# A change to a kernel

A Trainium2 kernel in Tile for eight cores. Each change is traced through the code before it is run; then its result is given, and at the end why.

## The inputs

From the reference program:

~~~python
kernel_name = 'mk_xattn_ffn_d1_seqx_r2_340537'
~~~

The reference program's inputs, by name, type and shape, before any split over the cores:

~~~text
x: bfloat16 [8, 512, 2048]
ctx_4096: bfloat16 [8, 512, 2048]
L0_ffn_W: bfloat16 [2048, 2048]
L0_ffn_bias: bfloat16 [2048]
L0_ffn_A: bfloat16 [16, 16, 2048]
L0_ffn_Bf: bfloat16 [16, 2048, 16]
L0_ffn_coeffs: bfloat16 [16]
L0_ffn_scales: bfloat16 [16]
~~~

## The kernel

This version passes the check below.

~~~python
import numpy as np
import concourse.bass as bass
import concourse.tile as tile
from concourse import mybir
from concourse.libnrt import (
    PhysicalAddress,
    get_dma_mask_from_physical,
    logical_to_physical_core_id,
)
BF = mybir.dt.bfloat16
FH = mybir.dt.float16
F32 = mybir.dt.float32
OP = mybir.AluOpType
ACT = mybir.ActivationFunctionType
ENG = mybir.EngineType
GROUPS = [list(range(8))]
P = 128
CORES = ("core_a", "core_b", "hbm")
def input_shard_spec():
    return {
        "x": (CORES, None, None),
        "ctx_4096": (CORES, None, None),
        "L0_ffn_W": (CORES, None),
        "L0_ffn_Bf": (None, CORES, None),
    }
def _bases():
    s = 1 / np.sqrt(512.0)
    ks = np.concatenate([[256], np.arange(1, 256)])[None, :]
    cyc, odd = 2 * np.pi * ks / 512, 2 * np.pi * (2 * np.arange(256)[None, :] + 1) / 1024
    j = np.arange(256)[:, None]
    h = np.where(j == 0, 0.5, 1.0)
    FC, FS, NC, NS = (s * f(w * (j - 255.5)) for w in (cyc, odd) for f in (np.cos, np.sin))
    KC, KS, KN, KM = (s * f(w * j) * h for w in (cyc, odd) for f in (np.cos, np.sin))
    FC[:, 0] = 0
    KS[:, 0] = 0
    dc = np.zeros((256, 128))
    dc[:, 0] = h[:, 0] / 1024
    last = np.zeros((128, 128))
    last[0, 0] = 0.5
    wr = np.where(ks.T == 256, 1.0, 2.0)
    t = np.arange(256)[None, :] + 0.5
    IC, IS = wr * np.cos(cyc.T * t), -wr * np.sin(cyc.T * t)
    IC[0] = 0
    HC, HS = np.cos(odd.T * t), -np.sin(odd.T * t)
    fold = lambda m: m.reshape(2, 128, -1).transpose(1, 0, 2).reshape(128, -1)
    fwd = np.concatenate([fold(m) for m in (FC, FS, KC, KS, dc)] + [last] + [fold(m) for m in (KN, KM, NC, NS)], 1)
    inv = np.concatenate([fold(m) for m in (IC, IS, IC / 2, IS / 2, HC, HS)], 1)
    eye = np.eye(128)
    eyes = np.concatenate([eye, eye, eye, -eye], 1)
    return (a.astype(np.float16) for a in (fwd, inv, eyes))
def kernel(tc, ins, outs):
    nc = tc.nc
    x, ctx = ins["x"], ins["ctx_4096"]
    W, A, Bf = ins["L0_ffn_W"], ins["L0_ffn_A"], ins["L0_ffn_Bf"]
    out = outs[0]
    fwd_np, inv_np, eyes_np = _bases()
    fwd_d = nc.inline_tensor(fwd_np, name="fwd_basis")
    inv_d = nc.inline_tensor(inv_np, name="inv_basis")
    eyes_d = nc.inline_tensor(eyes_np, name="eyes")
    NFW = fwd_np.shape[1]
    flip_d = nc.dram_tensor("flip", [256, 2048], FH)
    land = nc.dram_tensor("land", [3, 7, P * 1024], BF)
    from contextlib import ExitStack
    with ExitStack() as es:
        pool = lambda name, bufs=1, **k: es.enter_context(tc.sbuf_pool(name=name, bufs=bufs, **k))
        const = pool("const")
        keep = pool("keep")
        small = pool("small", 4)
        mids = ExitStack()
        mpool = lambda name, bufs: mids.enter_context(tc.sbuf_pool(name=name, bufs=bufs))
        mid, dbl, tri, quad = mpool("mid", 1), mpool("dbl", 2), mpool("tri", 3), mpool("quad", 4)
        ps = es.enter_context(tc.psum_pool(name="ps", bufs=2))
        xt = keep.tile([P, 4, 2048], BF, name="xt")
        x2 = xt[:].bitcast(FH)
        wall = keep.tile([P, 8, 16, 256], FH, name="wall")
        wmine = keep.tile([P, 16, 256], FH, name="wmine")
        fwd = const.tile([P, NFW], FH, name="fwd")
        inv = const.tile([P, 6, 2, 256], FH, name="inv")
        eyes = const.tile([P, 512], FH, name="eyes")
        vl = const.tile([P, 2048], BF, name="vl")
        eyeb = const.tile([P, P], BF, name="eyeb")
        bt = const.tile([P, 2, 256], FH, name="bt")
        eps = const.tile([P, 1], F32, name="eps")
        junk = const.tile([P, 1], F32, name="junk")
        avg = const.tile([P, P], FH, name="avg")
        xi = const.tile([P, 2], mybir.dt.int32, name="xi")
        ki = const.tile([P, 2, 4], mybir.dt.int32, name="ki")
        ones = const.tile([1, P], FH, name="ones")
        yi = const.tile([P, 2], mybir.dt.int32, name="yi")
        mv1 = const.tile([P, 4, 2], F32, name="mv1")
        rs1 = const.tile([P, 4], F32, name="rs1")
        wa = wall[:, 0:2].rearrange("p a j o -> p (a j o)").bitcast(BF).rearrange("p (i d) -> p i d", i=4)
        mrow = wall[:, 3, 0, :]
        jk = wall[:, 2, 0:8].rearrange("p j o -> p (j o)")
        tt, ts = nc.vector.tensor_tensor, nc.vector.tensor_scalar
        at = bass.IndirectOffsetOnAxis
        order, first_order = ExitStack(), ExitStack()
        order.enter_context(tc.manual_schedule(engines={ENG.PE, ENG.Activation, ENG.DVE}))
        first_order.enter_context(tc.manual_schedule(engines={ENG.Pool, ENG.SP}))
        nc.vector.memset(eps[:], 1e-5)
        nc.vector.memset(avg[:], -1 / 2048.0)
        nc.vector.memset(ones[:], 1.0)
        nc.scalar.activation(junk[:], eps[:], ACT.Sqrt)
        nc.gpsimd.iota(xi[:], pattern=[[-P, 2]], base=511, channel_multiplier=-1)
        for j in range(2):
            nc.sync.dma_start(out=xt[:, j, :], in_=x[0, j * P : (j + 1) * P, :])
            last_x = nc.gpsimd.indirect_dma_start(out=xt[:, 2 + j, :], out_offset=None, in_=x[0], in_offset=at(ap=xi[:, j : j + 1], axis=0))
        nc.gpsimd.iota(ki[:], pattern=[[-P * 4, 2], [1, 4]], base=1020, channel_multiplier=-4)
        nc.gpsimd.iota(yi[:], pattern=[[-P, 2]], base=255, channel_multiplier=-1)
        kts = []
        def load_ctx(c):
            kt = dbl.tile([P, 4, 512], BF, name="kt")
            first = nc.sync.dma_start(out=kt[:, 0:2, :], in_=ctx[0, 255:511, c * 512 : (c + 1) * 512].rearrange("(j p) f -> p j f", p=P))
            for j in range(2):
                nc.gpsimd.indirect_dma_start(
                    out=kt[:, 2 + j, :],
                    out_offset=None,
                    in_=ctx[0].rearrange("r (c f) -> (r c) f", c=4),
                    in_offset=at(ap=ki[:, j, c : c + 1], axis=0),
                )
            nc.sync.dma_start(out=vl[:, c * 512 : (c + 1) * 512], in_=ctx[0, 511, c * 512 : (c + 1) * 512].partition_broadcast(P))
            kts.append(kt)
            return first
        load_ctx(0)
        nc.gpsimd.dma_start(out=fwd[:, 0:2432], in_=fwd_d[:, 0:2432])
        nc.gpsimd.dma_start(out=inv[:, 0:2], in_=inv_d[:, 0:1024].rearrange("p (m t f) -> p m t f", m=2, t=2))
        tc.add_manual_dep(
            load_ctx(1).ins,
            last_x.ins.name,
            mybir.DependencyInfo(mybir.DependencyClass.Sync, mybir.DependencyReason.DATA),
            reason="x first",
        )
        nc.gpsimd.dma_start(out=fwd[:, 2432:NFW], in_=fwd_d[:, 2432:NFW])
        bfl = wall[:, 3, 2:4, :].bitcast(BF)
        cw = small.tile([P, 2, 2], BF, name="cw", bufs=1)
        wv = small.tile([P, 2], F32, name="wv", bufs=1)
        def load_weights():
            nc.sync.dma_start(out=eyes[:], in_=eyes_d[:, :])
            nc.sync.dma_start(out=wa[:, 0:2, :], in_=W[:, :].rearrange("(h p) d -> p h d", p=P))
            for h in range(2):
                nc.sync.dma_start(
                    out=bfl[:, h, :].rearrange("p (e r) -> p e r", e=16),
                    in_=Bf[:, h * P : (h + 1) * P, :].rearrange("e o r -> o e r"),
                )
                for i, nm in enumerate(("L0_ffn_coeffs", "L0_ffn_scales")):
                    src = ins[nm][h * 8 : (h + 1) * 8].unsqueeze(1).unsqueeze(2).to_broadcast([8, 16, 1])
                    nc.sync.dma_start(out=cw[:, h, i : i + 1], in_=src)
            nc.sync.dma_start(out=wa[:, 2:4, :], in_=A[:, :, :].rearrange("e r d -> (e r) d").rearrange("(h p) d -> p h d", p=P))
            nc.sync.dma_start(out=inv[:, 2:6], in_=inv_d[:, 1024:3072].rearrange("p (m t f) -> p m t f", m=4, t=2))
        FC, FS, KC, KS, KN, KM, NC, NS = range(8)
        fb = lambda m, t, f: fwd[:, m * 512 + (m >= 4) * 384 + t * 256 + f * P :][:, 0:P]
        IC, IS, GC, GS, HC, HS = range(6)
        vl2 = vl[:].bitcast(FH)
        def dft(dst, m, src, extra=(), tag="a"):
            if tag == "a":
                pt = ps.tile([P, 2, 512], F32, name="dftps", tag="a")
                out = [pt[:, 0, :], pt[:, 1, :]]
            else:
                out = [ps.tile([P, 512], F32, name="dftps1", tag=tag)[:] for _ in range(2)]
            for f in range(2):
                mms = [(fb(m, t, f), src[:, t, :]) for t in range(2)] + (list(extra) if f == 0 else [])
                for i, (a, b) in enumerate(mms):
                    nc.tensor.matmul(out[f], lhsT=a, rhs=b, start=(i == 0), stop=(i == len(mms) - 1))
                if tag != "a":
                    nc.scalar.copy(dst[:, f, :], out[f])
            if tag == "a":
                nc.scalar.copy(dst, pt[:])
        KF, K, QF, Q, S = ([None] * 4 for _ in range(5))
        def k_fold(c, eng, parts=range(3)):
            cs = slice(c * 512, (c + 1) * 512)
            kt = kts[c]
            if 0 in parts:
                KF[c] = dbl.tile([P, 2, 512], FH, name="ke"), kt[:, 0:2, :].bitcast(FH)
            ke, ko = KF[c]
            if 0 in parts:
                eng.tensor_tensor(out=ke[:], in0=kt[:, 0:2, :], in1=kt[:, 2:4, :], op=OP.add)
            if 1 in parts:
                eng.tensor_tensor(out=ko, in0=kt[:, 0:2, :], in1=kt[:, 2:4, :], op=OP.subtract)
            if 2 in parts:
                eng.tensor_tensor(out=ke[:], in0=ke[:], in1=vl2[:, cs].unsqueeze(1).to_broadcast([P, 2, 512]), op=OP.subtract)
        def k_cyc(c, parts=(0, 1)):
            ke, ko = KF[c]
            if 0 in parts:
                K[c] = tri.tile([P, 4, 512], FH, name="kc"), tri.tile([P, 4, 512], FH, name="ks")
                dft(K[c][0][:, 0:2], KC, ke)
            if 1 in parts:
                const_part = [(fwd[:, 2048 + t * P : 2176 + t * P], ke[:, t, :]) for t in range(2)]
                const_part.append((fwd[0:1, 2304:2432], vl2[0:1, c * 512 : (c + 1) * 512]))
                dft(K[c][1][:, 0:2], KS, ko, const_part)
        def k_odd(c):
            (ke, ko), (kc, ks) = KF[c], K[c]
            dft(kc[:, 2:4], KN, ke)
            dft(ks[:, 2:4], KM, ko)
        def q_fold(c, eng=nc.vector):
            cs = slice(c * 512, (c + 1) * 512)
            xn = dbl.tile([P, 4, 512], FH, name="xn")
            qe = dbl.tile([P, 2, 512], FH, name="qe")
            QF[c] = qe, xn[:, 0:2, :]
            for j in range(4):
                ts(out=xn[:, j, :], in0=xt[:, j, cs], scalar1=mv1[:, j, 0:1], scalar2=rs1[:, j : j + 1], op0=OP.subtract, op1=OP.mult)
            eng.tensor_tensor(out=qe[:], in0=xn[:, 0:2, :], in1=xn[:, 2:4, :], op=OP.add)
            eng.tensor_tensor(out=xn[:, 0:2, :], in0=xn[:, 0:2, :], in1=xn[:, 2:4, :], op=OP.subtract)
        def q_dft(c):
            qe, qo = QF[c]
            Q[c] = qc, qs = mid.tile([P, 2, 512], FH, name="qc"), mid.tile([P, 2, 512], FH, name="qs")
            dft(qc[:], FC, qe)
            dft(qs[:], FS, qo)
        def cross(c):
            (qc, qs), (kc, ks) = Q[c], K[c]
            S[c] = s = mid.tile([P, 2, 2, 512], FH, name="S")
            tt(out=s[:, 0], in0=qc[:], in1=kc[:, 0:2], op=OP.mult)
            tt(out=s[:, 1], in0=qc[:], in1=ks[:, 0:2], op=OP.mult)
            tt(out=qc[:], in0=qs[:], in1=ks[:, 0:2], op=OP.mult)
            tt(out=qs[:], in0=qs[:], in1=kc[:, 0:2], op=OP.mult)
            tt(out=s[:, 0], in0=s[:, 0], in1=qc[:], op=OP.add)
            tt(out=s[:, 1], in0=s[:, 1], in1=qs[:], op=OP.subtract)
        scs, eos = {}, {}
        def corr(c, ct):
            cp = ps.tile([P, 2, 256], F32, name="cp", tag="corr")
            for m in range(2):
                for f in range(2):
                    nc.tensor.matmul(cp[:, m, :], lhsT=S[c][:, m, f, ct * P : (ct + 1) * P], rhs=inv[:, IC + m, f, :], start=(f == 0), stop=(f == 1))
            eo = dbl.tile([P, 2, 256], F32, name="eo")
            nc.scalar.copy(eo[:], cp[:])
            eos[c, ct] = eo
        def corr_sum(c, ct):
            eo = eos[c, ct]
            sc = quad.tile([P, 2, 257], F32, name="sc")
            scs[c, ct] = sc
            flat = sc[:].rearrange("p a b -> p (a b)")
            pool_tt = nc.gpsimd.tensor_tensor
            pool_tt(out=flat[:, 1:256], in0=eo[:, 0, 0:255], in1=eo[:, 1, 0:255], op=OP.add)
            pool_tt(out=flat[:, 257:512], in0=eo[:, 0, 1:256], in1=eo[:, 1, 1:256], op=OP.subtract)
            pool_tt(out=flat[:, 512:513], in0=eo[:, 0, 255:256], in1=eo[:, 1, 255:256], op=OP.add)
            pool_tt(out=flat[:, 0:1], in0=eo[:, 0, 0:1], in1=eo[:, 1, 0:1], op=OP.subtract)
        wns = {}
        def top(c, cts):
            ws = []
            for ct in cts:
                m8, n8 = small.tile([P, 8], F32, name="m8"), small.tile([P, 8], F32, name="n8")
                nm = small.tile([P, 2], F32, name="nm")
                ex = quad.tile([P, 2, 256], FH, name="ex")
                rest = dbl.tile([P, 2, 256], F32, name="rest")
                wns[c, ct] = ex, nm
                ws.append((scs[c, ct][:, :, 0:256], m8, n8, nm, ex, rest))
            for cp, m8, n8, nm, ex, rest in ws:
                nc.vector.max(out=m8[:], in_=cp)
            for cp, m8, n8, nm, ex, rest in ws:
                ts(out=nm[:, 0:1], in0=m8[:, 0:1], scalar1=-1.0, scalar2=None, op0=OP.mult)
                nc.scalar.activation(ex[:], cp, ACT.Exp, bias=nm[:, 0:1], scale=1.0)
            for cp, m8, n8, nm, ex, rest in ws:
                nc.vector.match_replace(out=rest[:], in_to_replace=m8[:], in_values=cp, imm_value=-3.0e38)
            for cp, m8, n8, nm, ex, rest in ws:
                nc.vector.max(out=n8[:], in_=rest[:])
            for cp, m8, n8, nm, ex, rest in ws:
                nc.vector.scalar_tensor_tensor(out=ex[:], in0=cp, scalar=n8[:, 3:4], in1=ex[:], op0=OP.is_ge, op1=OP.mult, accum_out=nm[:, 1:2])
            for cp, m8, n8, nm, ex, rest in ws:
                nc.vector.reciprocal(nm[:, 1:2], nm[:, 1:2])
        def top_scale(c, ct):
            ex, nm = wns[c, ct]
            nc.scalar.mul(ex[:], ex[:], nm[:, 1:2])
        WF = [None] * 4
        def w_fold(c, ct):
            if ct == 0:
                WF[c] = mid.tile([P, 4, 512], FH, name="wf")
            wn = wns[c, ct][0]
            wp = ps.tile([P, 4, P], F32, name="wp", tag="corr")
            for t in range(2):
                o2 = wp[:, 2 * t : 2 * t + 2, :]
                for h in range(2):
                    nc.tensor.matmul(o2, lhsT=wn[:, h, t * P : (t + 1) * P], rhs=eyes[:, h * 256 : (h + 1) * 256], start=(h == 0), stop=(h == 1))
            nc.scalar.copy(WF[c][:, :, ct * P : (ct + 1) * P], wp[:])
        WS = [None] * 4
        def w_dft(c, parts=(0, 1)):
            wfr = WF[c][:].rearrange("p (t e) c -> p e t c", e=2)
            if 0 in parts:
                new = (lambda nm: mid.tile([P, 4, 512], FH, name=nm)) if c < 3 else (lambda nm: dbl.tile([P, 4, 512], FH, name="xn"))
                WS[c] = new("wc"), new("ws")
            wc, ws = WS[c]
            other = "a" if c < 3 else "conv"
            for i in parts:
                dft(wc[:, 2 * i : 2 * i + 2], (FC, NC)[i], wfr[:, 0])
                dft(ws[:, 2 * i : 2 * i + 2], (FS, NS)[i], wfr[:, 1], tag=other)
        PR = [None] * 4
        def conv_mul(c):
            (kc, ks), (wc, ws) = K[c], WS[c]
            pr = mid.tile([P, 4, 512], FH, name="pr")[:] if c < 3 else mid.tile([P, 2, 2, 512], FH, name="S")[:].rearrange("p a b f -> p (a b) f")
            PR[c] = pr, kc
            for h in (slice(0, 4),) if c < 3 else (slice(0, 2), slice(2, 4)):
                tt(out=pr[:, h], in0=kc[:, h], in1=wc[:, h], op=OP.mult)
                tt(out=kc[:, h], in0=kc[:, h], in1=ws[:, h], op=OP.mult)
                tt(out=wc[:, h], in0=ks[:, h], in1=wc[:, h], op=OP.mult)
                tt(out=ws[:, h], in0=ks[:, h], in1=ws[:, h], op=OP.mult)
                tt(out=kc[:, h], in0=kc[:, h], in1=wc[:, h], op=OP.subtract)
                tt(out=pr[:, h], in0=pr[:, h], in1=ws[:, h], op=OP.add)
        cvs, evs, uvs = {}, {}, {}
        def conv(c, i):
            t, o = divmod(i, 2)
            re, im = PR[c]
            cv = cvs[c, i] = ps.tile([P, 512], F32, name="cv", tag="conv")
            g, h = ((GC, re), (HS, im)) if o == 0 else ((HC, re), (GS, im))
            mms = [(inv[:, m, f, t * P : (t + 1) * P], src[:, f + (2 if m >= HC else 0), :]) for m, src in (g, h) for f in range(2)]
            if o == 0:
                mms.insert(0, (ones[:], K[c][1][0:1, 0, :]))
            for k, (a, b) in enumerate(mms):
                nc.tensor.matmul(cv[:], lhsT=a, rhs=b, start=(k == 0), stop=(k == len(mms) - 1))
        def conv_out(c, i, eng=None):
            t, o = divmod(i, 2)
            if o == 0:
                evs[c, t] = mid.tile([P, 2, 512], FH, name="ev")
            ev = evs[c, t]
            nc.scalar.copy(ev[:, o, :], cvs[c, i][:])
            if o == 1:
                eng = eng or nc.gpsimd
                uv = uvs[c, t] = mid.tile([P, 2, 512], FH, name="uv")
                eng.tensor_tensor(out=uv[:, 0, :], in0=ev[:, 0, :], in1=ev[:, 1, :], op=OP.add)
                eng.tensor_tensor(out=uv[:, 1, :], in0=ev[:, 0, :], in1=ev[:, 1, :], op=OP.subtract)
        def residual(c, t, eng):
            both = slice(t, t + 3, 2)
            cs = slice(c * 512, (c + 1) * 512)
            eng.tensor_tensor(out=x2[:, both, cs], in0=uvs[c, t][:], in1=xt[:, both, cs], op=OP.add)
        def w_small():
            tt(out=wv[:], in0=cw[:, :, 0], in1=cw[:, :, 1], op=OP.mult)
            for g in range(2):
                pt = ps.tile([P, 2, P], BF, name="pt", tag="conv")
                for h in range(2):
                    nc.tensor.transpose(pt[:, h, :], bfl[:, h, g * P : (g + 1) * P], eyeb[:])
                ts(out=bt[:, g, :].rearrange("p (h q) -> p h q", h=2), in0=pt[:], scalar1=wv[:, g : g + 1], scalar2=None, op0=OP.mult)
        def w_eff(j):
            pw = ps.tile([P, 2, 256], F32, name="pw", tag="conv")
            for k in range(2):
                ds = slice((j + k) * P, (j + k + 1) * P)
                for g in range(2):
                    nc.tensor.matmul(pw[:, k, :], lhsT=wa[:, 2 + g, ds], rhs=bt[:, g, :], start=(g == 0), stop=False)
                for h in range(2):
                    nc.tensor.matmul(pw[:, k, h * P : (h + 1) * P], lhsT=wa[:, h, ds], rhs=eyes[:, 0:P], start=False, stop=(h == 1))
            nc.scalar.copy(wmine[:, j : j + 2, :], pw[:])
        def w_centre():
            pm = ps.tile([P, 256], F32, name="pm", tag="conv")
            for j in range(16):
                nc.tensor.matmul(pm[:], lhsT=avg[:], rhs=wmine[:, j, :], start=(j == 0), stop=(j == 15))
            return lambda: nc.scalar.copy(mrow, pm[:])
        def w_subtract(j, eng):
            eng.tensor_tensor(out=wmine[:, j : j + 4, :], in0=wmine[:, j : j + 4, :], in1=mrow.unsqueeze(1).to_broadcast([P, 4, 256]), op=OP.add)
        gathers = ExitStack()
        def w_gather():
            cc = gathers.enter_context(tc.collective(replica_groups=GROUPS, shared_outs=[wall[:]], sems=1))
            inc = cc.remote_dma_broadcast_einops(
                wall[:].rearrange("p r j o -> p r (j o)"),
                wmine[:].rearrange("p j o -> p (j o)"),
                remote_sem=cc.sems[0],
                repeat="R p f -> S p R f",
            )
            return lambda: cc.wait_inc(cc.sems[0], inc, acquire=[wall[:]])
        xT = lambda l: wmine[:, (l % 2) * 8 : (l % 2) * 8 + 8, :].rearrange("p a (b q) -> p (a b) q", b=2)
        def transp(l, j0, n):
            tp = ps.tile([P, n, P], FH, name="tp", tag="corr")
            for j in range(n):
                nc.tensor.transpose(tp[:, j, :], x2[:, l, (j0 + j) * P : (j0 + j + 1) * P], eyes[:, 0:P])
            nc.scalar.copy(xT(l)[:, j0 : j0 + n, :], tp[:])
        def ffn(fp, l, o0, js, n=1024, first=0):
            w = min(n, 512)
            for o in range(first, n, 512):
                r = (o0 + o) // 256
                for j in js:
                    nc.tensor.matmul(
                        fp[:, o // 512, 0:w].rearrange("p (r o) -> p r o", o=256),
                        lhsT=xT(l)[:, j, :],
                        rhs=wall[:, r : r + w // 256, j, :],
                        start=(j == 0),
                        stop=(j == 15),
                    )
        double_last = lambda c: nc.scalar.mul(vl2[:, c * 512 : (c + 1) * 512], vl[:, c * 512 : (c + 1) * 512], 2.0)
        double_last(0)
        sm = small.tile([P, 2], F32, name="sm")
        nc.scalar.activation(jk, xt[:, 2, :], ACT.Square, accum_out=sm[:, 1:2])
        nc.scalar.activation(jk, xt[:, 2, :], ACT.Identity, accum_out=sm[:, 0:1])
        load_weights()
        for j in (0, 1, 3):
            st = small.tile([P, 4, 6], F32, name="st")
            for c in range(4):
                nc.vector.bn_stats(out=st[:, c, :], in_=xt[:, j, c * 512 : (c + 1) * 512])
            nc.vector.bn_aggr(out=mv1[:, j, :], in_=st[:])
        ts(out=sm[:], in0=sm[:], scalar1=1 / 2048.0, scalar2=None, op0=OP.mult)
        nc.vector.tensor_copy(mv1[:, 2, 0:1], sm[:, 0:1])
        tt(out=mv1[:, 2, 1:2], in0=sm[:, 0:1], in1=sm[:, 0:1], op=OP.mult)
        tt(out=mv1[:, 2, 1:2], in0=sm[:, 1:2], in1=mv1[:, 2, 1:2], op=OP.subtract)
        nc.scalar.activation(rs1[:], mv1[:, :, 1], ACT.Sqrt, bias=eps[:], scale=1.0)
        nc.scalar.activation(junk[:], rs1[:, 0:1], ACT.Exp, scale=0.0)
        k_fold(0, nc.vector)
        nc.vector.reciprocal(rs1[:], rs1[:])
        q_fold(0)
        warm = ps.tile([P, 512], F32, name="warm", tag="conv")
        for i in range(32):
            nc.tensor.matmul(warm[:], lhsT=avg[:], rhs=xt[:, i // 12, (i % 4) * 512 : (i % 4 + 1) * 512], start=True, stop=True)
        k_cyc(0)
        double_last(1)
        k_fold(1, nc.gpsimd)
        q_dft(0)
        q_fold(1)
        cross(0)
        k_odd(0)
        k_cyc(1)
        nc.vector.tensor_copy(eyeb[:], eyes[:, 0:P])
        w_small()
        corr(0, 0)
        corr_sum(0, 0)
        corr(0, 1)
        corr_sum(0, 1)
        load_ctx(2)
        q_dft(1)
        corr(0, 2)
        corr_sum(0, 2)
        corr(0, 3)
        corr_sum(0, 3)
        for c in range(3):
            if c > 0:
                corr_sum(c, 2)
                corr_sum(c, 3)
                top_scale(c - 1, 2)
                top_scale(c - 1, 3)
            top(c, (0, 1))
            if c == 0:
                k_odd(1)
                load_ctx(3)
                double_last(2)
                k_fold(2, nc.gpsimd)
            if c > 0:
                k_cyc(c + 1, [1])
                w_fold(c - 1, 2)
                w_fold(c - 1, 3)
                if c == 1:
                    mean_out()
                w_dft(c - 1)
                if c == 1:
                    for j in range(0, 16, 4):
                        w_subtract(j, nc.gpsimd)
                    gathered = w_gather()
                    double_last(3)
                    k_fold(3, nc.gpsimd)
            else:
                for j in range(0, 10, 2):
                    w_eff(j)
            top_scale(c, 0)
            top_scale(c, 1)
            if c > 0:
                w_fold(c, 0)
                w_fold(c, 1)
            else:
                for j in range(10, 16, 2):
                    w_eff(j)
            cross(c + 1)
            corr(c + 1, 0)
            corr(c + 1, 1)
            corr_sum(c + 1, 0)
            corr_sum(c + 1, 1)
            if c < 2:
                q_fold(c + 2)
            else:
                top(2, (2, 3))
            if c > 0:
                k_odd(c + 1)
                if c == 2:
                    corr(3, 2)
                    corr(3, 3)
                    corr_sum(3, 2)
                    corr_sum(3, 3)
                    top_scale(2, 2)
                    top_scale(2, 3)
                    w_fold(2, 2)
                    w_fold(2, 3)
                conv_mul(c - 1)
            else:
                w_fold(0, 0)
                w_fold(0, 1)
            if c > 0:
                conv(c - 1, 0)
                conv(c - 1, 1)
                conv_out(c - 1, 0)
                conv_out(c - 1, 1)
            if c < 2:
                top(c, (2, 3))
                q_dft(c + 2)
                corr(c + 1, 2)
                corr(c + 1, 3)
            if c > 0:
                residual(c - 1, 0, nc.gpsimd)
            if c > 0:
                conv(c - 1, 2)
                conv(c - 1, 3)
                conv_out(c - 1, 2)
                conv_out(c - 1, 3)
            if c < 2:
                k_cyc(c + 2, [0])
            if c == 0:
                mean_out = w_centre()
            if c == 1:
                residual(0, 1, nc.gpsimd)
        residual(1, 1, nc.gpsimd)
        gathered()
        gathers.close()
        top(3, (0, 1))
        w_dft(2, [0])
        top(3, (2, 3))
        w_dft(2, [1])
        top_scale(3, 0)
        top_scale(3, 1)
        w_fold(3, 0)
        w_fold(3, 1)
        transp(0, 0, 8)
        fps = [ps.tile([P, 2, 512], F32, name="fp", tag="a")]
        conv_mul(2)
        top_scale(3, 2)
        top_scale(3, 3)
        w_fold(3, 2)
        w_fold(3, 3)
        w_dft(3)
        conv(2, 0)
        conv(2, 1)
        conv_out(2, 0)
        conv_out(2, 1)
        nc.scalar.activation(junk[:], wns[3, 3][1][:, 1:2], ACT.Sqrt)
        residual(2, 0, nc.gpsimd)
        conv_mul(3)
        conv(2, 2)
        conv(2, 3)
        conv_out(2, 2)
        conv_out(2, 3)
        residual(2, 1, nc.gpsimd)
        ffn(fps[0], 0, 0, range(6))
        transp(1, 0, 8)
        ffn(fps[0], 0, 0, range(6, 8))
        transp(1, 0, 8)
        first_order.close()
        bias = vl
        nc.sync.dma_start(out=bias[:], in_=ins["L0_ffn_bias"][:].partition_broadcast(P))
        stats = {}
        def rstd2(l, cs):
            if l not in stats:
                stats[l] = small.tile([P, 4, 6], F32, name="st2"), small.tile([P, 4], F32, name="mv2")
            st, mv = stats[l]
            for c in cs:
                nc.vector.bn_stats(out=st[:, c, :], in_=x2[:, l, c * 512 : (c + 1) * 512])
            if 3 in cs:
                nc.vector.bn_aggr(out=mv[:, 0:2], in_=st[:])
                nc.scalar.activation(mv[:, 3:4], mv[:, 1:2], ACT.Sqrt, bias=eps[:], scale=1.0)
                nc.vector.reciprocal(mv[:, 3:4], mv[:, 3:4])
        def add_bias(l, c0, n):
            cs = slice(c0 * 512, (c0 + n) * 512)
            tt(out=x2[:, l, cs], in0=x2[:, l, cs], in1=bias[:, cs], op=OP.add)
        fps.append(ps.tile([P, 2, 512], F32, name="fp", tag="a"))
        ffn(fps[1], 0, 1024, range(8))
        transp(0, 8, 4)
        ffn(fps[0], 0, 0, range(8, 12))
        transp(1, 8, 4)
        rstd2(0, range(3))
        add_bias(0, 0, 3)
        rstd2(1, range(3))
        conv(3, 0)
        conv_out(3, 0)
        conv(3, 1)
        conv_out(3, 1, nc.vector)
        residual(3, 0, nc.vector)
        rstd2(0, [3])
        ffn(fps[1], 0, 1024, range(8, 12))
        transp(0, 12, 4)
        add_bias(0, 3, 1)
        conv(3, 2)
        conv_out(3, 2)
        conv(3, 3)
        conv_out(3, 3, nc.vector)
        residual(3, 1, nc.vector)
        nc.sync.dma_start(out=flip_d[:, :].rearrange("(t p) d -> p t d", p=P), in_=x2[:, 2:4, :])
        for j in range(2):
            nc.gpsimd.indirect_dma_start(out=x2[:, 2 + j, :], out_offset=None, in_=flip_d[:, :], in_offset=at(ap=yi[:, j : j + 1], axis=0))
        mids.close()
        fin = pool("fin", 1, reuse_waits="tile")
        pieces = [(l, o0, 1024) for l in range(3) for o0 in (0, 1024)] + [(3, 0, 512), (3, 512, 512), (3, 1024, 512), (3, 1536, 256), (3, 1792, 256)]
        lands = []
        for k, (l, o0, n) in enumerate(pieces):
            if k < 3:
                lands.append(land[k].rearrange("r (p o) -> p r o", p=P))
            else:
                lands.append(fin.tile([P, 7, n], BF, name=f"land{k}")[:])
        def finish_cols(cc, k, fp, mv):
            l, o0, n = pieces[k]
            ob = fin.tile([P, 1024], BF, name="ob", bufs=4)
            os_ = slice(o0, o0 + n)
            nc.vector.scalar_tensor_tensor(out=ob[:, 0:n], in0=fp.rearrange("p a b -> p (a b)")[:, 0:n], scalar=mv[:, 3:4], in1=x2[:, l, os_], op0=OP.mult, op1=OP.add)
            ls = slice(l * P, (l + 1) * P)
            ld = lands[k]
            for arm in tc.SwitchCoreId([ENG.Pool, ENG.SP], n=128):
                r = arm.logical % 8
                base = arm.logical - r
                phys = lambda q: logical_to_physical_core_id(base + q, arm.node_id_4, trn_type="TRN2")
                if r == 0:
                    if k == 0:
                        cc.wait_entry_barrier(synchronizes=[land[:]] + lands[3:])
                    tot = sum(bin(get_dma_mask_from_physical(phys(q), arm.pa.phys)).count("1") for q in range(1, 8))
                    nc.sync.dma_start(out=out[0, ls, os_], in_=ob[:, 0:n])
                    cc.wait_inc(cc.sems[k], tot, acquire=[ld])
                    nc.sync.dma_start(out=out[1:8, ls, os_].rearrange("r p o -> p r o"), in_=ld)
                else:
                    dp = PhysicalAddress.from_phys(phys(0), node_id=arm.node_id_4)
                    cc.remote_dma(
                        ld[:, r - 1, :],
                        ob[:, 0:n],
                        remote_sem=cc.sems[k],
                        pid=dp.pnc,
                        routing_id=dp.rid,
                        dma_engine_mask=get_dma_mask_from_physical(arm.pa.phys, dp.phys),
                    )
        with tc.collective(replica_groups=GROUPS, shared_outs=[land[:]] + lands[3:], sems=len(pieces)) as cc:
            for k, (l, o0, n) in enumerate(pieces):
                if o0 == 0 and l > 0:
                    rstd2(l, [3] if l == 1 else range(4))
                    add_bias(l, 0, 4)
                if l == 0:
                    fp = fps[k]
                    ffn(fp, l, o0, range(12, 16))
                else:
                    fp = ps.tile([P, 2, 512], F32, name="fp", tag="a")
                    ffn(fp, l, o0, range(16), n)
                if k == 0:
                    transp(1, 12, 4)
                elif o0 == 0 and l < 3:
                    transp(l + 1, 0, 8)
                    transp(l + 1, 8, 8)
                finish_cols(cc, k, fp[:], stats[l][1])
        order.close()
~~~

## The check

Each version is built for the chip and then run in the instruction-level simulator with its race detector on. The run must end, and the outputs must be finite and agree with the reference within bounds. A version can fail by a data race, a semaphore race, a deadlock, NaN or inf, wrong values, a read of memory that it has not written, or a refusal by the build. The simulator fills memory that was never written with NaN and refuses most reads of bytes that still belong to an earlier tile. Tile gives a tile its slot at its first write; tiles of one tag take their slots in the order in which the code first writes them, while other ready work may be reordered; a deadlock over slots is found when the kernel is built. The race detector takes semaphore waits and drains, with what follows from them, as order. Queue order serves between TensorE's matmuls and transposes, except in the row-tile case below; on another engine it does not order a compute instruction's write after an earlier compute instruction's read, whatever the distance. It also counts as data races, when nothing orders them, two engines on one PSUM bank and 32-partition quadrant, reads included; two matmuls from different row tiles of one tiling mode into one bank and quadrant; and two Pool instructions in which different Q7 cores both read or both write the same 16 partitions, the cores being counted from each operand's start partition. A wait on an engine's compute instruction covers its earlier compute instructions. Most reads of SBUF or PSUM bytes last written under another tensor's name are refused, padding included.

## Change 1, to the kernel above

~~~diff
--- before.py
+++ after.py
@@ -431,7 +431,11 @@
                 w_fold(c - 1, 3)
                 if c == 1:
                     mean_out()
-                w_dft(c - 1)
+                w_dft(c - 1, [0])
+                if c == 2:
+                    cross(3)
+                    top(2, (2, 3))
+                w_dft(c - 1, [1])
                 if c == 1:
                     for j in range(0, 16, 4):
                         w_subtract(j, nc.gpsimd)
@@ -449,15 +453,14 @@
             else:
                 for j in range(10, 16, 2):
                     w_eff(j)
-            cross(c + 1)
+            if c < 2:
+                cross(c + 1)
             corr(c + 1, 0)
             corr(c + 1, 1)
             corr_sum(c + 1, 0)
             corr_sum(c + 1, 1)
             if c < 2:
                 q_fold(c + 2)
-            else:
-                top(2, (2, 3))
             if c > 0:
                 k_odd(c + 1)
                 if c == 2:
@@ -470,6 +473,8 @@
                     w_fold(2, 2)
                     w_fold(2, 3)
                 conv_mul(c - 1)
+                if c == 2:
+                    top(3, (0, 1))
             else:
                 w_fold(0, 0)
                 w_fold(0, 1)
@@ -485,6 +490,11 @@
                 corr(c + 1, 3)
             if c > 0:
                 residual(c - 1, 0, nc.gpsimd)
+            if c == 2:
+                w_dft(2, [0])
+                top(3, (2, 3))
+                top_scale(3, 0)
+                top_scale(3, 1)
             if c > 0:
                 conv(c - 1, 2)
                 conv(c - 1, 3)
@@ -499,16 +509,9 @@
         residual(1, 1, nc.gpsimd)
         gathered()
         gathers.close()
-        top(3, (0, 1))
-        w_dft(2, [0])
-        top(3, (2, 3))
         w_dft(2, [1])
-        top_scale(3, 0)
-        top_scale(3, 1)
         w_fold(3, 0)
         w_fold(3, 1)
-        transp(0, 0, 8)
-        fps = [ps.tile([P, 2, 512], F32, name="fp", tag="a")]
         conv_mul(2)
         top_scale(3, 2)
         top_scale(3, 3)
@@ -517,9 +520,9 @@
         w_dft(3)
         conv(2, 0)
         conv(2, 1)
+        transp(0, 0, 8)
         conv_out(2, 0)
         conv_out(2, 1)
-        nc.scalar.activation(junk[:], wns[3, 3][1][:, 1:2], ACT.Sqrt)
         residual(2, 0, nc.gpsimd)
         conv_mul(3)
         conv(2, 2)
@@ -527,10 +530,6 @@
         conv_out(2, 2)
         conv_out(2, 3)
         residual(2, 1, nc.gpsimd)
-        ffn(fps[0], 0, 0, range(6))
-        transp(1, 0, 8)
-        ffn(fps[0], 0, 0, range(6, 8))
-        transp(1, 0, 8)
         first_order.close()
         bias = vl
         nc.sync.dma_start(out=bias[:], in_=ins["L0_ffn_bias"][:].partition_broadcast(P))
@@ -548,45 +547,62 @@
         def add_bias(l, c0, n):
             cs = slice(c0 * 512, (c0 + n) * 512)
             tt(out=x2[:, l, cs], in0=x2[:, l, cs], in1=bias[:, cs], op=OP.add)
-        fps.append(ps.tile([P, 2, 512], F32, name="fp", tag="a"))
-        ffn(fps[1], 0, 1024, range(8))
-        transp(0, 8, 4)
-        ffn(fps[0], 0, 0, range(8, 12))
-        transp(1, 8, 4)
+        pieces = [(l, o0, 1024) for l in range(3) for o0 in (0, 1024)] + [(3, 0, 512), (3, 512, 512), (3, 1024, 512), (3, 1536, 256), (3, 1792, 256)]
+        def finish(ob, k, fp):
+            l, o0, n = pieces[k]
+            nc.vector.scalar_tensor_tensor(
+                out=ob[:, 0:n],
+                in0=fp.rearrange("p a b -> p (a b)")[:, 0:n],
+                scalar=stats[l][1][:, 3:4],
+                in1=x2[:, l, o0 : o0 + n],
+                op0=OP.mult,
+                op1=OP.add,
+            )
+        fps = [ps.tile([P, 2, 512], F32, name="fp", tag="a")]
+        nc.scalar.activation(junk[:], wns[3, 3][1][:, 1:2], ACT.Sqrt)
+        ffn(fps[0], 0, 0, range(8))
+        transp(1, 0, 8)
         rstd2(0, range(3))
-        add_bias(0, 0, 3)
         rstd2(1, range(3))
         conv(3, 0)
+        conv(3, 1)
         conv_out(3, 0)
-        conv(3, 1)
         conv_out(3, 1, nc.vector)
         residual(3, 0, nc.vector)
         rstd2(0, [3])
-        ffn(fps[1], 0, 1024, range(8, 12))
+        transp(0, 8, 4)
+        ffn(fps[0], 0, 0, range(8, 12))
         transp(0, 12, 4)
-        add_bias(0, 3, 1)
+        add_bias(0, 0, 4)
+        ffn(fps[0], 0, 0, range(12, 16))
+        ob0 = fwd[:, 0:1024].bitcast(BF)
+        finish(ob0, 0, fps[0][:])
         conv(3, 2)
+        conv(3, 3)
         conv_out(3, 2)
-        conv(3, 3)
         conv_out(3, 3, nc.vector)
         residual(3, 1, nc.vector)
+        transp(1, 8, 8)
+        fps.append(ps.tile([P, 2, 512], F32, name="fp", tag="a"))
         nc.sync.dma_start(out=flip_d[:, :].rearrange("(t p) d -> p t d", p=P), in_=x2[:, 2:4, :])
         for j in range(2):
             nc.gpsimd.indirect_dma_start(out=x2[:, 2 + j, :], out_offset=None, in_=flip_d[:, :], in_offset=at(ap=yi[:, j : j + 1], axis=0))
         mids.close()
         fin = pool("fin", 1, reuse_waits="tile")
-        pieces = [(l, o0, 1024) for l in range(3) for o0 in (0, 1024)] + [(3, 0, 512), (3, 512, 512), (3, 1024, 512), (3, 1536, 256), (3, 1792, 256)]
         lands = []
         for k, (l, o0, n) in enumerate(pieces):
             if k < 3:
                 lands.append(land[k].rearrange("r (p o) -> p r o", p=P))
             else:
                 lands.append(fin.tile([P, 7, n], BF, name=f"land{k}")[:])
-        def finish_cols(cc, k, fp, mv):
+        def finish_cols(cc, k, fp):
             l, o0, n = pieces[k]
-            ob = fin.tile([P, 1024], BF, name="ob", bufs=4)
             os_ = slice(o0, o0 + n)
-            nc.vector.scalar_tensor_tensor(out=ob[:, 0:n], in0=fp.rearrange("p a b -> p (a b)")[:, 0:n], scalar=mv[:, 3:4], in1=x2[:, l, os_], op0=OP.mult, op1=OP.add)
+            if k == 0:
+                ob = ob0
+            else:
+                ob = fin.tile([P, 1024], BF, name="ob", bufs=4)[:]
+                finish(ob, k, fp)
             ls = slice(l * P, (l + 1) * P)
             ld = lands[k]
             for arm in tc.SwitchCoreId([ENG.Pool, ENG.SP], n=128):
@@ -617,14 +633,13 @@
                     add_bias(l, 0, 4)
                 if l == 0:
                     fp = fps[k]
-                    ffn(fp, l, o0, range(12, 16))
+                    if k == 1:
+                        ffn(fp, l, o0, range(16))
                 else:
                     fp = ps.tile([P, 2, 512], F32, name="fp", tag="a")
                     ffn(fp, l, o0, range(16), n)
-                if k == 0:
-                    transp(1, 12, 4)
-                elif o0 == 0 and l < 3:
+                if o0 == 0 and l in (1, 2):
                     transp(l + 1, 0, 8)
                     transp(l + 1, 8, 8)
-                finish_cols(cc, k, fp[:], stats[l][1])
+                finish_cols(cc, k, fp[:])
         order.close()
~~~

### Trace

1. The diff, hunk by hunk.
   - Loop, c == 2: `w_dft(1)` is split, with `cross(3)` and `top(2, (2, 3))` between its halves (tags "a", S, ex, rest, sc). At c = 1 the halves stay adjacent.
   - The old `cross(3)` and `top(2, (2, 3))` places are removed.
   - `top(3, (0, 1))` goes after `conv_mul(1)`.
   - `w_dft(2, [0])`, `top(3, (2, 3))` and the scales of (3,0) and (3,1) go before `conv(1, 2)`.
   - After the loop: `transp(0, 0, 8)` goes after `conv(2, 1)`, and the early `fps` work goes.
   - Tail: `finish` is new; piece 0 is finished into `ob0 = fwd[:, 0:1024].bitcast(BF)` before `mids.close()`; conv(3) is reordered; `transp(1, 8, 8)` is in one piece.
   - Collective: k = 0 runs no ffn, and k = 1 runs all 16 j.

2. `cross(3)` earlier: are its inputs written? Q[3] comes from `q_dft(c + 2)` at c = 1. K[3] cosines come from `k_cyc(c + 2, [0])` at c = 1, and sines from `k_cyc(c + 1, [1])` at c = 2, above the new place. `cross` reads only blocks 0:2, so the later `k_odd(3)`, which writes 2:4, is untouched by it. S has one slot; S[2] was last read by `corr(2, 3)` at c = 1. The first write of S[3] follows that release.

3. Can `top(2, (2, 3))` get its slots? `ex` has four: (1,2), (1,3), (2,0), (2,1) are occupied. The new pair needs those of (1,2) and (1,3), last read by `w_fold(c - 1, 2)` and `w_fold(c - 1, 3)`, which stand above `w_dft(1, [0])`. `nm` also has four; the old ones end at `top_scale(1, 2)` and `top_scale(1, 3)` at the head of the trip. Its `sc` tiles come from `corr_sum(2, 2)` and `corr_sum(2, 3)`, also at the head. No slot is waited for from below.

4. `top(3, (0, 1))` takes the `ex` slots of (2,0) and (2,1), released by `w_fold(2, 0)` and `w_fold(2, 1)` earlier in the trip. `top(3, (2, 3))` takes those of (2,2) and (2,3), released by `w_fold(2, 2)` and `w_fold(2, 3)` in the `if c == 2` block. The `sc` tiles of (3,2) and (3,3) reuse those of (2,2) and (2,3), read by the now earlier top. Pool computes `corr_sum(3, 2)` before the DVE needs it, and of the DVE's work that waits only on earlier work. No cycle between Pool and DVE.

5. Does `w_dft(2, [0])` overwrite live wc or ws? Both have one slot. Tiles of c = 1 are last used by `conv_mul(1)`, above; the following `conv(1, 2)` and `conv(1, 3)` read `pr` and `kc`. WF[2] is complete, since all four folds precede. WF[3], in the same single slot, is first written by `w_fold(3, 0)`, after `w_dft(2, [1])`. PSUM tag "a" has two two-bank slots and every dft tile is copied out at once. These calls now sit inside the gather's context; they touch neither `wall` nor `wmine`.

6. `transp(0, 0, 8)` reads columns 0..1023 of row block 0, finished by `residual(0, 0)` and `residual(1, 0)`. It writes `wmine[:, 0:8]`, the gather's source, but still after `gathered()` and `gathers.close()`, further from them than before. Its PSUM tile is 8 × 128 × 2 = 2048 bytes, one bank of tag "corr", copied before `conv_out(2, 0)`.

7. Tag "a" in the tail. `fps[0]` is first written by `ffn(fps[0], 0, 0, range(8))`, after `w_dft(3)`, whose "a" tiles were copied. Its two banks receive j = 0..7, 8..11, 12..15; start falls only on j = 0 and stop only on j = 15, one group per bank. The Trainium skill's PSUM page says a first matmul clears bits over its own bank only, so the two halves do not harm each other. `fps[1]` takes its slot at k = 1. At k = 2 the next tile needs `fps[0]`, released by `finish(ob0, 0, ...)`. No wait on something later.

8. Is x transposed before the bias enters? For l = 0, `transp(0, 0, 8)`, `transp(0, 8, 4)` and `transp(0, 12, 4)` precede `add_bias(0, 0, 4)`; `rstd2(0, range(3))` and `rstd2(0, [3])` precede it too, the latter after `residual(3, 0)`. For l = 1, `transp(1, 0, 8)` and `transp(1, 8, 8)` follow the needed residuals; `rstd2(1, [3])` and `add_bias(1, 0, 4)` stay in the loop at k = 2. `finish` for piece 0 reads x2 with the bias and `mv[:, 3:4]` already set. Values agree with the earlier algebra.

9. `ob0` over `fwd`: are basis columns 0..1023 (FC, FS) still needed? The last readers are the matmuls of `w_dft(3)`, before the write in program order, and Tile tracks that read before write on the same tensor. Every dft is over by then. fp16 to bf16 keeps the size, and the view belongs to the same tensor, so the DMA reads bytes written under `fwd`. The write is 1024 elements, and `n` for piece 0 is 1024. It has one PSUM input and SBUF others, legal on VectorE. Nothing writes `fwd` afterwards, so both the local DMA and `remote_dma` of k = 0 read stable bytes.

10. conv(3): `conv(3, 0)` and `conv(3, 1)` hold both "conv" slots, then both are copied; likewise 2 and 3. The earlier "conv" tiles from `w_dft(3)` and `conv(2, 3)` are already copied. `ev` and `uv` have single slots, with the readers `residual(2, 1)` and `residual(3, 0)` above the next writes.

11. Collective loop. At k = 1, `ffn(fp, 0, 1024, range(16))` reads xT(0), complete. xT(2) overwrites it at k = 2, after that ffn in PE order and with Tile's wait on the ACT copy. `o0 == 0 and l in (1, 2)` gives transposes at k = 2 and k = 4: xT(3) replaces xT(1) after the last l = 1 ffn at k = 3. The removed `transp(1, 12, 4)` is covered by `transp(1, 8, 8)`. The `sems`, `tot` and lands are unchanged; `ob` tiles are now ten in four slots.

12. The flip DMA reads row blocks 2 and 3 after `residual(3, 1)`; `mids.close()` still follows every mid tile's use. The Sqrt activation reads `nm` of (3,3), the last `nm` tile, so its slot is not reclaimed. How the collective's entry holds back senders is not printed, but k = 0 lands in DRAM as before.

13. Forecast: no fault stands. The riskiest new access is the write of `ob0` over the live basis; it is closed by `w_dft(3)` being the last reader of `fwd`, above it. The next riskiest, the moved tops, find their slots released above. The version should pass.

Verdict before the run: it passes the check (chance of passing: 86 in 100).

### Result

The version passed the check.

## Why change 1 passed

A near version deadlocked:

~~~text
concourse.bass_interp.DeadlockException: Deadlock detected!
Tile fp_2135 (needed by I-2136, InstMatmult from kernel.py::366) is waiting for a slot of tag 'a' of pool 'ps' (bufs=2); all of that tag's slots are held by fp_1517, fp_1919.
If the tiles on a line above must be live at the same time, raise bufs= for their tag or give some of them another tag.
Core 0, ins I-1528, BassTilePoolBoundary (release boundary of pool mid) from kernel.py::590 deadlocked waiting for instruction I-1627, InstDMACopy from kernel.py::616 to complete in instruction I-1528
[cut]
~~~

From that version to this one:

~~~diff
--- before.py
+++ after.py
@@ -576,5 +576,5 @@
         add_bias(0, 0, 4)
         ffn(fps[0], 0, 0, range(12, 16))
-        ob0 = mid.tile([P, 2, 512], FH, name="qc")[:].rearrange("p a b -> p (a b)").bitcast(BF)
+        ob0 = fwd[:, 0:1024].bitcast(BF)
         finish(ob0, 0, fps[0][:])
         conv(3, 2)
~~~

The place most easily broken is the buffer for piece 0. `finish(ob0, 0, fps[0][:])` fills it before `mids.close()`, but its readers stand in the collective after that close: `nc.sync.dma_start(out=out[0, ls, os_], in_=ob[:, 0:n])` and `cc.remote_dma`. The line that keeps this right is `ob0 = fwd[:, 0:1024].bitcast(BF)`: `fwd` comes from `const`, which stays open. Columns 0..1023 are FC and FS, last read by the matmuls of `w_dft(3)`, above the write.

The near version took `ob0` from `mid` (tag `qc`). Its message has I-1528, the release boundary of pool mid, waiting for I-1627, an InstDMACopy. Counted from the hunk's line numbers, `kernel.py::616` is that output DMA. So the pool could not be released until an output DMA that stands after the close had finished. That DMA likely needs the release in turn: `fin` opens after it, and the collective's `lands[3:]` and entry barrier use `fin` tiles. The cut hides this half. Tiles and instructions share one numbering (fp_2135 is needed by I-2136), and `fps.append` stands just above the close, I-1528. So fp_1517 is likely `fps[1]`, fp_1919 the k = 2 accumulator and fp_2135 the k = 3 one, stalled as a consequence: `finish` for k = 1 and k = 2 writes `ob` tiles of `fin`.

The rule, from message and code: a pool's release waits for every reader of its tiles, later ones included.

On a chip. No chip run of this version is shown, and a pass in the simulator leaves that open.

The trace in hindsight. Step 12 came nearest the deciding point, "`mids.close()` still follows every mid tile's use", but did not tie it to `ob0`. Step 9 justified `fwd` by its readers and bytes, without asking which pool holds a buffer read after the close, so the main risk was only partly closed.

Step 10 is false in "`ev` and `uv` have single slots, with the readers `residual(2, 1)` and `residual(3, 0)`": `residual` reads `uvs`; `ev` is read by the two `eng.tensor_tensor` lines in `conv_out`. The order still holds.

Step 6 overstates a write: `transp(0, 0, 8)` fills 8 of the 16 blocks of `xT(0)`, which is `wmine[:, 0:4]`, not `wmine[:, 0:8]`. Its conclusion is unaffected.

Step 12 leaves the collective's entry as not printed; the pass settles that doubt for the simulator only. Step 7's slot order, with `fps[0]` released before k = 2, is confirmed by the build.

To carry over. When work is moved ahead of a pool's close, check which pool holds each buffer that a later DMA still reads: a tile of the closing pool makes the release wait for that DMA, while a tile of a pool that stays open does not.
